# A change to a kernel

A Trainium2 kernel in raw Bass. Each change is traced through the code before it is run; then its result is given, and at the end why.

## The inputs

From the reference program:

~~~python
kernel_name = 'mk_flamingo_gated_d2_seqx_r4_040c79'
~~~

The reference program's inputs, by name, type and shape:

~~~text
x: float32 [2, 1024, 256]
ctx_768: float32 [2, 154, 192]
g_xattn: float32 [2]
g_ffn: float32 [2]
L0_xattn_Wq: float32 [256, 1024]
L0_xattn_Wk: float32 [192, 1024]
L0_xattn_Wv: float32 [192, 1024]
L0_xattn_Wo: float32 [1024, 256]
L0_xattn_bo: float32 [256]
L0_ffn_W1: float32 [8, 256, 1024]
L0_ffn_b1: float32 [8, 1024]
L0_ffn_W2: float32 [8, 512, 256]
L0_ffn_b2: float32 [8, 256]
L0_ffn_Wr: float32 [256, 8]
L0_ffn_br: float32 [8]
L1_xattn_Wq: float32 [256, 1024]
L1_xattn_Wk: float32 [192, 1024]
L1_xattn_Wv: float32 [192, 1024]
L1_xattn_Wout: float32 [1024, 256]
L1_xattn_bout: float32 [256]
L1_ffn_cn_w1: float32 [256, 256]
L1_ffn_cn_b1: float32 [256]
L1_ffn_cn_w2: float32 [256, 128]
L1_ffn_cn_b2: float32 [128]
L1_ffn_cn_w3: float32 [128, 64]
L1_ffn_cn_b3: float32 [64]
L1_ffn_cn_w4: float32 [64, 1]
L1_ffn_cn_b4: float32 [1]
L1_ffn_gc_w1: float32 [256, 128]
L1_ffn_gc_b1: float32 [128]
L1_ffn_gc_w2: float32 [128, 64]
L1_ffn_gc_b2: float32 [64]
L1_ffn_gc_w3: float32 [64, 1]
L1_ffn_gc_b3: float32 [1]
L1_ffn_adaptive_range: float32 [1]
~~~

## The kernel

This version passes the check below. Parts that the changes do not touch are left out, as marked.

~~~python
from contextlib import ExitStack
import numpy as np
import concourse.bass as bass
from concourse import mybir
F32 = mybir.dt.float32
U32 = mybir.dt.uint32
ALU = mybir.AluOpType
ACT = mybir.ActivationFunctionType
AX = mybir.AxisListType
P = 128
EPS = 1e-5
class Attention:
    def __init__(self, index, heads_per_step, keys, remainder_width, scale, bodies):
        self.index = index
# ... lines 15 to 21 left out
        self.scale = scale
# ... lines 23 to 25 left out
def flamingo(nc, t_in, out):
    B, S, D = t_in["x"].shape
    T = B * S
    NT = T // P
    DK = D // P
    _, NKEY, DC = t_in["ctx_768"].shape
    CK = DC // 2
    KEYS = B * NKEY
    INNER = t_in["L0_xattn_Wq"].shape[1]
    NC = INNER // P
    E, _, H2 = t_in["L0_ffn_W1"].shape
    H = H2 // 2
    HK = H // P
# ... lines 39 to 45 left out
    TOP = 2
    SLOTS = (TOP * T + E * (P - 1)) // P
    SLOTS += SLOTS % 2
    with ExitStack() as ctx:
        def sb(name, shape, dt=F32):
            return ctx.enter_context(nc.sbuf_tensor(name, shape, dt))
        sems = {}
        def sem(name):
            if name not in sems:
                sems[name] = ctx.enter_context(nc.semaphore(name))
            return sems[name]
        banks = ctx.enter_context(nc.psum_tensor("banks", [P, 8, 512], F32))
        x = sb("x", [P, NT, D])
        ident = sb("ident", [P, P])
        gates = sb("gates", [P, 4])
        stats = sb("stats", [P, NT, 6])
        mean_var = sb("mean_var", [P, NT, 2])
# ... lines 63 to 66 left out
        rstd = sb("rstd", [P, NT])
        xn = sb("xn", [P, D])
        x_biased = sb("x_biased", [P, 2, D])
        xT = sb("xT", [P, 2, DK, P])
        gated_bo = sb("gated_bo", [P, D])
        ctxT = sb("ctxT", [CK, 2, KEYS])
        ctx_rem1 = sb("ctx_rem1", [CK, 2, P])
        BLK = 4 * P
        NB = T // BLK
        CYCLES = 3
        ones = sb("ones", [P, P])
        before = sb("before", [P, P])
# ... lines 79 to 83 left out
            def part(self, n, pattern="p n -> p n", rows=P, dt=F32, **dims):
                view = self.buffer[0:rows, self.at:self.at + n]
                self.at += n
                if dt != F32:
                    view = view.bitcast(dt)
                return view.rearrange(pattern, **dims) if dims else view
        reg_a = Region("region_a", 2 * NC * 308 + 2 * NC * 3 * P + 6 * 640 + 4 * NC * P)
        K0 = reg_a.part(2 * NC * 308, "p (b c n) -> p b c n", b=2, c=NC)
        V = reg_a.part(2 * NC * 3 * P, "p (b c i n) -> p b c i n", b=2, c=NC, i=3)
# ... lines 93 to 100 left out
        reg_a.at = 0
# ... lines 102 to 104 left out
        reg_a.at = 0
# ... lines 106 to 108 left out
        twist = reg_a.part(4 * D * NB, "p (t d) -> p t d", d=D)
        reg_b = Region("region_b", 8704)
# ... lines 111 to 114 left out
        reg_b.at = 0
        xn_all = reg_b.part(NT * D, "p (t d) -> p t d", t=NT)
        xg = reg_b.part(2 * D, "p (r d) -> p r d", r=2)
        xgT = reg_b.part(2 * D, "p (r k n) -> p r k n", r=2, k=DK)
        y_slot = reg_b.part(2 * D, "p (r d) -> p r d", r=2)
        a_act = reg_b.part(2 * H, "p (r n) -> p r n", r=2)
# ... lines 121 to 126 stand in the diff
            at[0] += n
            return view.rearrange(pattern, **dims) if dims else view
        cur = late(NT * D, "p (t d) -> p t d", t=NT)
        curT = late(NB * DK * BLK, "p (j k n) -> p j k n", j=NB, k=DK)
        cw1 = late(DK * 256, "p (k n) -> p k n", k=DK)
# ... lines 132 to 134 left out
        gw1 = late(DK * 128, "p (k n) -> p k n", k=DK)
        gw2, gw3 = late(64), late(1, rows=64)
        gb1, gb2, gb3 = late(1), late(1, rows=64), late(1)
        reach = late(1)
        gw3_wide = late(P, rows=64)
        mean_sb = late(4, "p (k b) -> p k b", k=DK)
        g1, g2, g3 = late(2), late(2, rows=64), late(2)
        half_b4, half_gb3 = late(1), late(1)
# ... lines 143 to 148 stand in the diff
        Wr = sb("Wr", [P, DK, E])
        br = sb("br", [P, E])
        logits = sb("logits", [P, NT, E])
        top = sb("top", [P, NT, 8])
        top_at = sb("top_at", [P, NT, 8], U32)
# ... lines 154 to 160 left out
        slot_f = sb("slot_f", [P, TOP, NT])
        slot = sb("slot", [P, TOP, NT], U32)
        slot_now = sb("slot_now", [P, 2, TOP], U32)
        weight = sb("weight", [P, 4, NT])
        tiles_cmp = sb("tiles_cmp", [P, E, NT])
        tiles_of = sb("tiles_of", [P, E])
        tiles_end = sb("tiles_end", [P, E])
# ... lines 168 to 180 stand in the diff
        sums = sb("sums", [P, 2, 4])
        recip = sb("recip", [P, 2, 4])
        kmean = sb("kmean", [P, NC])
        scores = banks[:, 0:4, :].rearrange("p (r u) n -> p r u n", r=2)
# ... lines 185 to 188 left out
        def finals(eng, *names_counts):
            for name, count in names_counts:
                eng.wait_ge(sem(name), count)
        def load_keys_values(eng, layer):
            for w, dst, name in (("Wk", Wk, "wk_in"), ("Wv", Wv, "wv_in")):
                src = t_in[f"L{layer}_xattn_{w}"].rearrange("(k p) n -> p k n", p=CK)
# ... lines 195 to 200 left out
            eng.dma_start(gated_bo[:], t_in[n + bo].partition_broadcast(P)).then_inc(sem("bo_in"), 16)
# ... lines 202 to 215 left out
            pe.wait_ge(sem("wk_in"), 16 * (L.index + 1))
# ... lines 217 to 276 left out
        def pe_scores(pe, L, s, g, r, b):
            for u in range(2):
                K = K0[:, b, 2 * g + u, :] if L.index == 0 else K1[:, 2 * g + u, :]
# ... lines 280 to 347 left out
                                pe.wait_ge(sem("y_done"), t0 + t - 1)
# ... lines 349 to 360 left out
                                pe.wait_ge(sem("y_done"), t0 + t - 1)
# ... lines 362 to 384 left out
            pe.wait_ge(sem("y_done"), t0 + NT - 1)
            pe_out(pe, 1)
        def stats_of(dve, t, which, slot=None):
            into = stats[:, t, :] if slot is None else loop_stats[:, slot, :]
            dve.bn_stats(into, tile_of(x, t)).then_inc(sem(f"stats_{which}"), 1)
        def aggregate(dve, t, which, count, signal=True, slot=None):
# ... lines 391 to 396 left out
        def pool_rstd(pool, t, n, which, count, slot=None):
# ... lines 398 to 405 left out
        OUT = NT - 1
        def tile_of(buf, t):
            if isinstance(t, int):
                return buf[:, t, :]
            return buf[:, bass.ds(t, 1), :].rearrange("p a d -> p (a d)")
        def column_of(buf, t):
            return buf[:, t:t + 1] if isinstance(t, int) else buf[:, bass.ds(t, 1)]
# ... lines 413 to 423 left out
        def dve_attention(dve, L):
# ... lines 425 to 487 left out
                                         x_biased[:, r, :], ALU.mult, ALU.add).then_inc(sem("y_done"), 1)
            def emit(i, first, last, before, batch, after):
                for r in range(2):
                    t = 2 * i + r
                    t_first, t_last = first and r == 0, last and r == 1
                    for g in range(4):
# ... lines 494 to 496 left out
                            dve.wait_ge(sem("y_done"), t0 + t - 1)
# ... lines 498 to 515 left out
                        if g == 1 and not last:
                            dve.wait_ge(sem("xt_ps"), t0 + t + 2)
                            if L.index == 1:
                                dve.wait_ge(sem("rstd_in"), max(3, t + 2) if isinstance(t, int) else t + 2)
# ... lines 520 to 522 left out
                        if g == 2 and not first:
                            aggregate(dve, t - 2, "out", None, slot=r)
                        if g == 2 and mixing:
# ... lines 526 to 531 stand in the diff
            evacuate_probsT(STEPS - 1, 1)
            evacuate_o(STEPS - 2, 2, 1)
            evacuate_o(STEPS - 1, 3, 1)
            add_y(NT - 1, 1)
            for t in (NT - 2, NT - 1):
                dve.wait_ge(sem("y_done"), t0 + t + 1)
# ... lines 538 to 566 left out
            def emit(i, first, last, before, batch, after):
                for r in range(2):
                    t = 2 * i + r
                    t_first, t_last = first and r == 0, last and r == 1
                    for g in range(4):
                        s = 4 * t + g
                        if not (t_last and g == 3):
                            if not (t_first and g == 0):
                                act.wait_ge(sem("p_norm"), s0 + s)
                            exponentials((g + 1) % 4, s + 1)
                        if not (t_first and g == 0):
                            evacuate_probsT(s - 1, (g - 1) % 2)
                        if not t_last:
                            if g == 0:
                                evacuate_xT(t + 1, 1 - r)
                            if g == 1:
                                evacuate_q(t + 1, 1 - r, 0)
                            if g == 2:
                                evacuate_q(t + 1, 1 - r, 1)
# ... lines 586 to 600 left out
        def pool_attention(pool, L):
            t0, s0 = NT * L.index, STEPS * L.index
            def emit(i, first, last, before, batch, after):
                for r in range(2):
                    t = 2 * i + r
                    for g in range(4):
                        s = 4 * t + g
                        pool.wait_ge(sem("recip_ready"), s0 + s + 1)
                        gathering = L.index == 1 and (not isinstance(t, int) or t + 5 < NT)
                        if g == 1 and gathering:
                            pool.wait_ge(sem("slot_now_ready"), t + 6)
                        if not (first and r == 0 and g < 2):
                            pool.wait_ge(sem("pt_ps"), s0 + s - 1)
                        pr = probs[:, g % 2, :].rearrange("p (j n) -> p j n", j=L.hs)
                        whole = normed[:, g % 2, 0:512].rearrange("p (j n) -> p j n", j=L.hs)
                        rest = normed[:, g % 2, 512:640].rearrange("p (j n) -> p j n", j=L.hs)
                        rc = recip[:, g % 2, 0:L.hs].unsqueeze(2)
                        split = L.chunks * P
                        pool.tensor_tensor(whole, pr[:, :, 0:split], rc.broadcast_to([P, L.hs, split]), ALU.mult)
                        pool.tensor_tensor(rest, pr[:, :, split:L.width], rc.broadcast_to([P, L.hs, L.rw]),
                                           ALU.mult).then_inc(sem("p_norm"), 1)
                        if L.index == 1 and g == 0 and (not isinstance(t, int) or 1 <= t <= NT - 4):
                            pool_rstd(pool, t + 3, 1, "in", t + 3, slot=3 - r)
                        if g == 0 and gathering:
                            slots_now(pool, t + 5, 1 - r, t + 4)
                        if g == 1 and gathering:
                            gather(pool, t + 5, 1 - r)
                        if g == 3 and not first:
                            pool_rstd(pool, t - 2, 1, "out", OUT * L.index + t - 1, slot=r)
                        if g == 2:
                            pool.wait_ge(sem("xn_ready"), t0 + t + 1)
                            if not first:
                                pool.wait_ge(sem("y_done"), t0 + t - 1)
# ... lines 634 to 641 stand in the diff
            pool_rstd(pool, NT - 2, 2, "out", OUT * (L.index + 1))
        def pe_routing(pe):
            pe.wait_ge(sem("wr_in"), 32)
            pe.wait_ge(sem("y_done"), NT)
            for n in range(NT + 3):
                if n < NT:
                    pe.wait_ge(sem("xe_ready"), n + 1)
                    if n >= 4:
                        pe.wait_ge(sem("xet_sb"), n - 3)
                    for k in range(DK):
                        mm = pe.transpose(banks[:, n % 4, k * P:(k + 1) * P], xn_all[:, n, k * P:(k + 1) * P], ident[:])
                    mm.then_inc(sem("xet_ps"), 1)
                if n >= 3:
                    t = n - 3
                    pe.wait_ge(sem("xet_sb"), t + 1)
                    for k in range(DK):
                        mm = pe.matmul(misc_ps[:, t * E:(t + 1) * E], xeT[:, t % 4, k, :], Wr[:, k, :],
                                       start=(k == 0), stop=(k == DK - 1), skip_group_check=True)
                    mm.then_inc(sem("logit_ps"), 1)
            pe.wait_ge(sem("either_ready"), 1)
# ... lines 662 to 667 stand in the diff
                steps[0] += 1
                ins.then_inc(sem("route_step"), 1)
                dve.wait_ge(sem("route_step"), steps[0])
            dve.wait_ge(sem("rstd_out"), OUT)
            for t in range(NT):
                dve.tensor_scalar(xn_all[:, t, :], x[:, t, :], mean_var[:, t, 0:1], rstd[:, t:t + 1],
                                  ALU.subtract, ALU.mult).then_inc(sem("xe_ready"), 1)
            dve.wait_ge(sem("logit_ps"), NT)
            link(dve.tensor_tensor(logits[:], misc_ps[:, 0:NT * E].rearrange("p (t e) -> p t e", t=NT),
                                   br[:, :].unsqueeze(1).broadcast_to([P, NT, E]), ALU.add))
            for t in range(NT):
                last = dve.max(top[:, t, :], logits[:, t, :])
            link(last)
            for t in range(NT):
                last = dve.max_index(top_at[:, t, :], top[:, t, :], logits[:, t, :])
# ... lines 683 to 685 left out
            for c in range(TOP):
                last = dve.tensor_tensor(chosen[:, c], iota_e[:].unsqueeze(1).broadcast_to([P, NT, E]),
                                         top_atf[:, :, c].unsqueeze(2).broadcast_to([P, NT, E]), ALU.is_equal)
            link(last)
            dve.tensor_tensor(either[:], chosen[:, 0], chosen[:, 1], ALU.add).then_inc(sem("either_ready"), 1)
            dve.wait_ge(sem("rank_ps"), 1)
            link(dve.tensor_copy(totals[:], banks[:, 5, 0:NT * E].rearrange("p (t e) -> p t e", t=NT)))
            for e in range(E):
                last = dve.tensor_tensor_scan(upto[:, :, e], ones[:, 0:NT], totals[:, :, e], 0.0, ALU.mult, ALU.add)
            link(last)
            link(dve.tensor_tensor(tiles_cmp[:], upto[:, NT - 1, :].unsqueeze(2).broadcast_to([P, E, NT]),
# ... lines 697 to 703 stand in the diff
            link(dve.tensor_tensor(tiles_base[:], tiles_end[:], tiles_of[:], ALU.subtract))
            link(dve.tensor_tensor(place_i[:], upto[:], totals[:], ALU.subtract))
            link(dve.tensor_tensor(place[:], place_i[:], banks[:, 4, 0:NT * E].rearrange("p (t e) -> p t e", t=NT), ALU.add))
            link(dve.scalar_tensor_tensor(place_i[:], tiles_base[:].unsqueeze(1).broadcast_to([P, NT, E]), float(P),
                                          place[:], ALU.mult, ALU.add))
# ... lines 709 to 715 stand in the diff
            link(dve.tensor_scalar_mul(weight[:, 2, :], weight[:, 0, :], gates[:, 2:3]))
            dve.tensor_tensor(weight[:, 3, :], weight[:, 1, :], weight[:, 2, :], ALU.mult).then_inc(sem("weight_ready"), 1)
        def act_routing(act):
            for t in range(NT):
                act.wait_ge(sem("xet_ps"), t + 1)
                if t >= 4:
                    act.wait_ge(sem("logit_ps"), t - 3)
# ... lines 723 to 734 stand in the diff
                emit(i, False, False)
            emit(SLOTS // 2 - 1, False, True)
        def owner_of(eng, j):
# ... lines 738 to 762 stand in the diff
                    mm = pe.transpose(misc_ps[:, k * P:(k + 1) * P], xg[:, r, k * P:(k + 1) * P], ident[:])
                mm.then_inc(sem("xgt_ps"), 1)
            def hidden(e, r, part):
                for k in range(DK):
                    w = W1[:, bass.ds(e, 1), k, part * H:(part + 1) * H].rearrange("p a n -> p (a n)")
                    mm = pe.matmul(banks[:, 2 * r + part, :], xgT[:, r, k, :], w, start=(k == 0), stop=(k == DK - 1))
                mm.then_inc(sem("hg_ps" if part else "ha_ps"), 1)
# ... lines 770 to 776 left out
            def emit(i, first, last):
                for r in range(2):
                    j = 2 * i + r
                    final = last and r == 1
                    if not final:
                        e_next = owner_of(pe, j + 1)
                        pe.wait_ge(sem("xgt_sb"), j + 2)
                        if not (first and r == 0):
                            pe.wait_ge(sem("a_read"), j)
                        hidden(e_next, 1 - r, 0)
                    pe.wait_ge(sem("act_ready"), j + 1)
                    if not first:
                        pe.wait_ge(sem("at_sb"), j - 1)
                    for k in range(HK):
                        mm = pe.transpose(banks[:, 4 + r, k * P:(k + 1) * P], a_act[:, r, k * P:(k + 1) * P], ident[:])
                    mm.then_inc(sem("at_ps"), 1)
                    if not final:
                        if not (first and r == 0):
                            pe.wait_ge(sem("g_read"), j)
                        hidden(e_next, 1 - r, 1)
                    if not last:
                        turn_x(j + 2, i + 1, r)
                    e = owner_of(pe, j)
                    pe.wait_ge(sem("at_sb"), j + 1)
                    if not (first and r == 0):
                        pe.wait_ge(sem("ey_sb"), j)
                    for k in range(HK):
                        w = W2[:, bass.ds(e, 1), k, :].rearrange("p a n -> p (a n)")
                        mm = pe.matmul(o_ps[:, 0:D], actT[:, r, k, :], w, start=(k == 0), stop=(k == HK - 1))
                    mm.then_inc(sem("ey_ps"), 1)
# ... lines 807 to 809 left out
                act.wait_ge(sem("xgt_ps"), j + 1)
# ... lines 811 to 817 left out
            def emit(i, first, last):
                for r in range(2):
                    j = 2 * i + r
                    act.wait_ge(sem("at_ps"), j + 1)
                    if not first:
                        act.wait_ge(sem("ey_ps"), j - 1)
                    act.copy(actT[:, r], banks[:, 4 + r, :].rearrange("p (k n) -> p k n", k=HK)).then_inc(sem("at_sb"), 1)
                    if not (last and r == 1):
                        silu(j + 1, 1 - r)
                    if not last:
                        evacuate_x(j + 2, r)
            slot_bodies(act, emit)
        def dve_experts(dve):
# ... lines 831 to 845 left out
            def emit(i, first, last):
                for r in range(2):
                    j = 2 * i + r
                    if not (last and r == 1):
                        inputs(j + 1, 1 - r, not (first and r == 0))
                    e = owner_of(dve, j)
                    dve.wait_ge(sem("ey_ps"), j + 1)
                    if not first:
                        dve.wait_ge(sem(f"ey_out{r}"), 16 * i)
                    dve.tensor_tensor(y_slot[:, r], o_ps[:, 0:D], b2[:, bass.ds(e, 1), :].rearrange("p a n -> p (a n)"),
# ... lines 856 to 867 stand in the diff
            def ld(dst, src):
                eng.dma_start(dst, src).then_inc(sem("coupling_in"), 16)
            ld(cw1, t_in[n + "cn_w1"].rearrange("(k p) n -> p k n", p=P))
# ... lines 871 to 876 left out
            for m in range(2):
                ld(cb1[:, m:m + 1], t_in[n + "cn_b1"][m * P:(m + 1) * P].unsqueeze(1))
            for dst, src in ((cb2, "cn_b2"), (cb3, "cn_b3"), (gb1, "gc_b1"), (gb2, "gc_b2")):
                ld(dst, t_in[n + src].unsqueeze(1))
# ... lines 881 to 1000 stand in the diff
            with pool.Fori(0, CYCLES) as c:
                for j in range(NB):
                    tiles = slice(4 * j, 4 * j + 4)
                    pool.wait_ge(sem("coef_ready"), NB * c + j + 1)
                    for h in range(2):
                        src = slice(128, 256) if h == 0 else slice(0, 128)
# ... lines 1007 to 1010 left out
                    p.then_inc(sem("twist_ready"), 1)
        @block.sync
        def _(sp):
            xs = t_in["x"].rearrange("b s d -> (b s) d").rearrange("(t p) d -> p t d", p=P)
            c2 = t_in["ctx_768"].rearrange("b s d -> (b s) d")
            sp.dma_start(ctx_rows[:, 0:2], c2[0:256].rearrange("(r p) d -> p r d", p=P)).then_inc(sem("ctx_in"), 16)
            sp.dma_start(ctx_rows[0:KEYS - 256, 2], c2[256:KEYS]).then_inc(sem("ctx_in"), 16)
            sp.dma_start(x[:, 0:4], xs[:, 0:4]).then_inc(sem("x_first"), 16)
            load_keys_values(sp, 0)
            for name, g in (("g_xattn", 0), ("g_ffn", 2)):
                sp.dma_start(gates[:, g:g + 2], t_in[name].partition_broadcast(P)).then_inc(sem("gates_in"), 16)
            load_attention(sp, 0)
# ... lines 1023 to 1033 stand in the diff
                         .rearrange("p (e n) -> p e n", e=E)).then_inc(sem("b12_in"), 16)
            sp.dma_start(W2[:], t_in["L0_ffn_W2"].rearrange("e (k p) n -> p e k n", p=P)).then_inc(sem("w2_in"), 16)
            sp_experts(sp)
            for r in range(2):
                sp.wait_ge(sem(f"ey_out{r}"), 16 * (SLOTS // 2))
# ... lines 1039 to 1041 left out
            for j in range(NB):
                sp.wait_ge(sem("x_final"), j + 1)
                sp.dma_start(outs[:, 4 * j:4 * j + 4], x[:, 4 * j:4 * j + 4]).then_inc(sem("stored"), 16)
            sp.wait_ge(sem("stored"), 16 * NB)
        @block.gpsimd
# ... lines 1047 to 1062 stand in the diff
            pool.wait_ge(sem("ident_zero"), 1)
            pool.affine_select(out=ident[:], in_=ident[:], compare_op=ALU.not_equal, fill=1.0, base=0,
                               pattern=[[-1, P]], channel_multiplier=1).then_inc(sem("ident_ready"), 1)
# ... lines 1066 to 1080 stand in the diff
            for r in range(2):
                pool.wait_ge(sem(f"ey_out{r}"), 16 * (SLOTS // 2))
            for t in range(5):
# ... lines 1084 to 1086 left out
                if t == 1:
                    pool.memset(probs, 0.0).then_inc(sem("pads_zero"), 1)
                    pool.wait_ge(sem("bo_in"), 32)
                    pool.tensor_tensor(gated_bo[:], gated_bo[:], gates[:, 1:2].broadcast_to([P, D]), ALU.mult)\
                        .then_inc(sem("gbo_ready"), 1)
                    pool.wait_ge(sem("gbo_ready"), 2)
# ... lines 1093 to 1097 left out
            act.activation(gates[:], gates[:], ACT.Tanh).then_inc(sem("gates_ready"), 1)
# ... lines 1099 to 1159 left out
~~~

## The check

Each version is built for the chip and then run in the instruction-level simulator with its race detector on. The run must end, and the outputs must be finite and agree with the reference within bounds. A version can fail by a data race, a semaphore race, a deadlock, NaN or inf, wrong values, a read of memory that it has not written, or a refusal by the build. The simulator fills memory that was never written with NaN and refuses most reads of bytes that still belong to an earlier tile.

## Change 1, to the kernel above

~~~diff
--- before.py
+++ after.py
@@ -121,6 +121,16 @@
         g_act = reg_b.part(2 * H, "p (r n) -> p r n", r=2)
         xeT = reg_b.buffer[:, reg_b.at - 4 * H:reg_b.at - 4 * H + 4 * D].rearrange("p (r k n) -> p r k n", r=4, k=DK)
         actT = reg_b.part(2 * H, "p (r k n) -> p r k n", r=2, k=HK)
+        F16 = mybir.dt.float16
+        reg_b.at = NT * D
+        in_row = reg_b.part(TOP * NT * P // 2, "p (q m) -> p q m", dt=F16, q=TOP * NT)
+        numbered = reg_b.part(TOP * NT * SLOTS // 2, "p (q j) -> p q j", dt=F16, q=TOP * NT)
+        in_tile = reg_b.part(TOP * NT * SLOTS, "p (q j) -> p q j", q=TOP * NT)
+        reg_b.at = 6 * INNER + NC * D
+        iota_s = reg_b.part(SLOTS)
+        slot_start = reg_b.part(SLOTS)
+        iota_row = reg_b.part(P)
+        token_id = reg_b.part(NT)
         at = [0]
         def late(n, pattern="p n -> p n", rows=P, **dims):
             view = w1_region[0:rows, at[0]:at[0] + n]
@@ -143,6 +153,8 @@
         slope = late(2)
         level = late(4, "p (q b) -> p q b", q=2)
         level_part = late(2)
+        block_sum = late(DK * NB, "p (k j) -> p k j", k=DK)
+        mean_sum = late(4, "p (k b) -> p k b", k=DK)
         tf = late(NT)
         y_pair = late(4 * D, "p (r i d) -> p r i d", r=2, i=2)
         coef = late(NT * 4, "p (t q) -> p t q", t=NT)
@@ -168,13 +180,17 @@
         tiles_base = sb("tiles_base", [P, E])
         iota_e = sb("iota_e", [P, E])
         iota_t = sb("iota_t", [P, NT])
-        iota_s = sb("iota_s", [1, SLOTS])
+        slot_part = sb("slot_part", [P, 2, TOP, NT])
+        slot_low = sb("slot_low", [P, TOP, NT], U32)
+        token_of = sb("token_of", [P, SLOTS + 1], U32)
+        token_now = sb("token_now", [P, 2], U32)
         owner_cmp = xT.ap().rearrange("p r k n -> p (r k n)")[0:1, 0:SLOTS * E].rearrange("p (s e) -> p s e", s=SLOTS)
         owner_f = sb("owner_f", [1, SLOTS])
         owner = sb("owner", [1, SLOTS], mybir.dt.int32)
-        zeros = x_biased[:, 0, :]
-        x_slots = nc.dram_tensor("x_slots", [SLOTS * P, D], F32, kind="Internal").ap()
+        xn_rows = nc.dram_tensor("xn_rows", [T, D], F32, kind="Internal").ap()
         y_slots = nc.dram_tensor("y_slots", [SLOTS * P, D], F32, kind="Internal").ap()
+        row_of = slot_part[:, 0].rearrange("p c t -> p (c t)")
+        start_of = slot_part[:, 1].rearrange("p c t -> p (c t)")
         negmax = sb("negmax", [P, 2, 4])
         bias1 = sb("bias1", [P, 2, 4])
         shifted = sb("shifted", [P, 2, 4])
@@ -526,6 +542,11 @@
                             stats_of(dve, t + 4, "in", slot=2 + r)
                         if g == 3 and not t_first:
                             add_y(t - 1, 1 - r)
+                        if L.index == 1 and isinstance(t, int) and t >= NT - 5 and g < 3:
+                            early = 3 * (t - (NT - 5)) + g
+                            if early <= t - 3:
+                                dve.wait_ge(sem("rstd_out"), OUT + early + 1)
+                                first_cur(dve, early)
                         if g == 3 and mixing:
                             aggregate(dve, t + 4, "in", None, slot=2 + r)
             bodies(dve, L, emit)
@@ -634,8 +655,14 @@
                             pool.tensor_tensor(x_biased[:, r, :], tile_of(x, t), gated_bo[:],
                                                ALU.add).then_inc(sem("xb_ready"), 1)
             if L.index == 0:
+                pool.wait_ge(sem("eps_ready"), 1)
                 pool_rstd(pool, 0, 4, "in", 1)
+                pool.wait_ge(sem("gates_ready"), 1)
+                pool.wait_ge(sem("bo_in"), 16)
+                pool.tensor_tensor(gated_bo[:], gated_bo[:], gates[:, 0:1].broadcast_to([P, D]), ALU.mult)\
+                    .then_inc(sem("gbo_ready"), 1)
                 pool_rstd(pool, 4, NT - 4, "in", 2)
+                pool.wait_ge(sem("gbo_ready"), 1)
             else:
                 pool_rstd(pool, 0, 4, "in", 3)
             bodies(pool, L, emit)
@@ -662,6 +689,13 @@
             pe.matmul(banks[:, 4, 0:NT * E], before[:], either.rearrange("p t e -> p (t e)"), start=True, stop=True)
             pe.matmul(banks[:, 5, 0:NT * E], ones[:], either.rearrange("p t e -> p (t e)"), start=True, stop=True)\
                 .then_inc(sem("rank_ps"), 1)
+            pe.wait_ge(sem("numbered_ready"), 1)
+            for n in range(TOP * NT):
+                if n % 8 == 0:
+                    pe.wait_ge(sem("in_row_ready"), n // 8 + 1)
+                mm = pe.matmul(banks[:, 6, 0:SLOTS], in_row[:, n, :], numbered[:, n, :], start=(n == 0),
+                               stop=(n == TOP * NT - 1))
+            mm.then_inc(sem("token_ps"), 1)
         def dve_routing(dve):
             steps = [0]
             def link(ins):
@@ -697,7 +731,7 @@
                                    iota_t[:].unsqueeze(1).broadcast_to([P, E, NT]), ALU.is_gt))
             link(dve.tensor_reduce(tiles_of[:], tiles_cmp[:], AX.X, ALU.add))
             link(dve.tensor_tensor_scan(tiles_end[:], ones[:, 0:E], tiles_of[:], 0.0, ALU.mult, ALU.add))
-            link(dve.tensor_tensor(owner_cmp, iota_s[:].unsqueeze(2).broadcast_to([1, SLOTS, E]),
+            link(dve.tensor_tensor(owner_cmp, iota_s[0:1, :].unsqueeze(2).broadcast_to([1, SLOTS, E]),
                                    tiles_end[0:1, :].unsqueeze(1).broadcast_to([1, SLOTS, E]), ALU.is_ge))
             link(dve.tensor_reduce(owner_f[:], owner_cmp, AX.X, ALU.add))
             dve.tensor_scalar(owner[:], owner_f[:], float(E - 1), None, ALU.min).then_inc(sem("owner_ready"), 1)
@@ -709,7 +743,23 @@
             for c in range(TOP):
                 link(dve.tensor_tensor(place[:], chosen[:, c], place_i[:], ALU.mult))
                 link(dve.tensor_reduce(slot_f[:, c, :], place[:], AX.X, ALU.add))
-            dve.tensor_copy(slot[:], slot_f[:]).then_inc(sem("slot_ready"), 1)
+            link(dve.tensor_copy(slot[:], slot_f[:]))
+            link(dve.tensor_scalar(slot_low[:], slot[:], P - 1, None, ALU.bitwise_and))
+            link(dve.tensor_copy(slot_part[:, 0], slot_low[:]))
+            link(dve.tensor_tensor(slot_part[:, 1], slot_f[:], slot_part[:, 0], ALU.subtract))
+            link(dve.tensor_tensor(in_tile, slot_start.unsqueeze(1).broadcast_to([P, TOP * NT, SLOTS]),
+                                   start_of.unsqueeze(2).broadcast_to([P, TOP * NT, SLOTS]), ALU.is_equal))
+            for c in range(TOP):
+                n = slice(c * NT, (c + 1) * NT)
+                last = dve.tensor_tensor(numbered[:, n], in_tile[:, n],
+                                         token_id.unsqueeze(2).broadcast_to([P, NT, SLOTS]), ALU.mult)
+            last.then_inc(sem("numbered_ready"), 1)
+            for n in range(0, TOP * NT, 8):
+                dve.tensor_tensor(in_row[:, n:n + 8], iota_row.unsqueeze(1).broadcast_to([P, 8, P]),
+                                  row_of[:, n:n + 8].unsqueeze(2).broadcast_to([P, 8, P]), ALU.is_equal)\
+                    .then_inc(sem("in_row_ready"), 1)
+            dve.wait_ge(sem("token_ps"), 1)
+            dve.tensor_copy(token_of[:, 0:SLOTS], banks[:, 6, 0:SLOTS]).then_inc(sem("token_ready"), 1)
             dve.wait_ge(sem("margin_exp"), 1)
             link(dve.tensor_scalar_add(weight[:, 2, :], weight[:, 1, :], 1.0))
             link(dve.reciprocal(weight[:, 0, :], weight[:, 2, :]))
@@ -723,12 +773,6 @@
                 act.copy(xeT[:, t % 4], banks[:, t % 4, 0:D].rearrange("p (k n) -> p k n", k=DK)).then_inc(sem("xet_sb"), 1)
             act.wait_ge(sem("margin_ready"), 1)
             act.activation(weight[:, 1, :], weight[:, 0, :], ACT.Exp).then_inc(sem("margin_exp"), 1)
-        def pool_scatter(pool):
-            pool.wait_ge(sem("slot_ready"), 1)
-            for t in range(NT):
-                for c in range(TOP):
-                    pool.indirect_dma_start(out=x_slots, out_offset=bass.IndirectOffsetOnAxis(ap=slot[:, c, t:t + 1], axis=0),
-                                            in_=xn_all[:, t, :], in_offset=None).then_inc(sem("scattered"), 16)
         def slot_bodies(eng, emit):
             emit(0, True, False)
             with eng.Fori(1, SLOTS // 2 - 1) as i:
@@ -738,25 +782,19 @@
             return eng.value_load(owner[0:1, j:j + 1] if isinstance(j, int) else owner[0:1, bass.ds(j, 1)],
                                   min_val=0, max_val=E - 1)
         def sp_experts(sp):
-            xs = x_slots.rearrange("(j p) d -> p j d", p=P)
             ys = y_slots.rearrange("(j p) d -> p j d", p=P)
-            sp.wait_ge(sem("scattered"), 16 * TOP * NT)
-            for r in range(2):
-                sp.dma_start(xg[:, r], xs[:, r]).then_inc(sem(f"xg_in{r}"), 16)
+            sp.wait_ge(sem("xn_stored"), 16)
             load_keys_values(sp, 1)
             def emit(i, first, last):
                 for r in range(2):
                     j = 2 * i + r
-                    if not last:
-                        sp.wait_ge(sem("xgt_ps"), j + 1)
-                        sp.dma_start(xg[:, r], tile_of(xs, j + 2)).then_inc(sem(f"xg_in{r}"), 16)
                     sp.wait_ge(sem("ey_sb"), j + 1)
                     sp.dma_start(tile_of(ys, j), y_slot[:, r]).then_inc(sem(f"ey_out{r}"), 16)
             slot_bodies(sp, emit)
         def pe_experts(pe):
             pe.wait_ge(sem("w1_in"), 16)
             pe.wait_ge(sem("owner_ready"), 1)
-            pe.wait_ge(sem("slot_ready"), 1)
+            pe.wait_ge(sem("token_ready"), 1)
             def turn_x(j, i, r):
                 pe.wait_ge(sem(f"xg_in{r}"), 16 * (i + 1))
                 for k in range(DK):
@@ -856,12 +894,34 @@
                                       ALU.add).then_inc(sem("ey_sb"), 1)
             slot_bodies(dve, emit)
         def pool_experts(pool):
+            def tokens_now(j, r):
+                pool.tensor_copy(token_now[:, r:r + 1], column_of(token_of, j)).then_inc(sem("token_now_ready"), 1)
+            def gather_x(r):
+                pool.indirect_dma_start(out=xg[:, r, :], out_offset=None, in_=xn_rows,
+                                        in_offset=bass.IndirectOffsetOnAxis(ap=token_now[:, r:r + 1], axis=0))\
+                    .then_inc(sem(f"xg_in{r}"), 16)
+            pool.wait_ge(sem("token_ready"), 1)
+            for j in range(2):
+                tokens_now(j, j)
+            pool.wait_ge(sem("xn_stored"), 16)
+            for j in range(2):
+                pool.wait_ge(sem("token_now_ready"), j + 1)
+                gather_x(j)
+            pool.wait_ge(sem("xg_in0"), 16)
+            tokens_now(2, 0)
             def emit(i, first, last):
                 for r in range(2):
                     j = 2 * i + r
+                    if not last:
+                        pool.wait_ge(sem("xgt_ps"), j + 1)
+                        pool.wait_ge(sem("token_now_ready"), j + 3)
                     pool.wait_ge(sem("silu_done"), j + 1)
                     pool.wait_ge(sem("g_read"), j + 1)
                     pool.tensor_tensor(a_act[:, r, :], a_act[:, r, :], g_act[:, r, :], ALU.mult).then_inc(sem("act_ready"), 1)
+                    if not last:
+                        gather_x(r)
+                        pool.wait_ge(sem(f"xg_in{1 - r}"), 16 * (i + 1 + r))
+                        tokens_now(j + 3, 1 - r)
             slot_bodies(pool, emit)
         def load_coupling(eng):
             n = "L1_ffn_"
@@ -881,120 +941,160 @@
             for dst, src in ((cb4, "cn_b4"), (gb3, "gc_b3"), (reach, "adaptive_range")):
                 ld(dst, t_in[n + src].partition_broadcast(P))
         LOADS = 16
+        ORDER = [("turn", 0), ("turn", 1), ("l1", 0), ("turn", 2), ("l1", 1), ("turn", 3), ("l2", 0), ("l1", 2),
+                 ("l2", 1), ("l3", 0), ("l1", 3), ("l2", 2), ("l3", 1), ("l4", 0), ("l2", 3), ("l3", 2), ("l4", 1),
+                 ("l3", 3), ("l4", 2), ("l4", 3)]
+        def cycles(eng, emit):
+            emit(0)
+            with eng.Fori(1, CYCLES) as c:
+                emit(c)
         def pe_coupling(pe):
-            pe.wait_ge(sem("cur_ready"), NB)
-            pe.wait_ge(sem("coupling_in"), 16 * LOADS)
-            for k in range(DK):
-                for b in range(B):
-                    for t in range(NT // B):
-                        mm = pe.matmul(banks[:, 0, 2 * k + b:2 * k + b + 1], cur[:, b * NT // B + t, k * P:(k + 1) * P],
-                                       ones[:, 0:1], start=(t == 0), stop=(t == NT // B - 1))
-            mm.then_inc(sem("mean_ps"), 1)
-            pe.wait_ge(sem("mean_sb"), 1)
-            for k in range(DK):
-                mm = pe.matmul(banks[:, 1, 0:2], gw1[:, k, :], mean_sb[:, k, :], start=(k == 0), stop=(k == DK - 1))
-            mm.then_inc(sem("g_ps"), 1)
-            pe.wait_ge(sem("g_sb"), 1)
-            pe.matmul(banks[0:64, 2, 0:2], gw2, g1, start=True, stop=True).then_inc(sem("g_ps"), 1)
-            pe.wait_ge(sem("g_sb"), 2)
-            pe.wait_ge(sem("gw3_wide_ready"), 1)
-            pe.matmul(banks[:, 3, 0:2], gw3_wide, g2, start=True, stop=True).then_inc(sem("g_ps"), 1)
-            pe.wait_ge(sem("g_sb"), 3)
-            with pe.Fori(0, CYCLES) as c:
-                for j in range(NB):
-                    pe.wait_ge(sem("cur_ready"), NB * c + j + 1)
+            def stage(kind, j, c):
+                if kind == "turn":
+                    if isinstance(c, int):
+                        pe.wait_ge(sem("cur_first"), 4 * j + 4)
+                    else:
+                        pe.wait_ge(sem("cur_ready"), NB * (c - 1) + j + 1)
                     for k in range(DK):
                         for t in range(4):
                             mm = pe.transpose(banks[:, 2 * j + k, t * P:(t + 1) * P],
                                               cur[:, 4 * j + t, k * P:(k + 1) * P], ident[:])
                     mm.then_inc(sem("turn_ps"), 1)
-                for j in range(NB):
+                elif kind == "l1":
                     pe.wait_ge(sem("turn_sb"), NB * c + j + 1)
                     for m in range(2):
                         for k in range(DK):
                             mm = pe.matmul(banks[:, 2 * j + m, :], cw1[:, k, m * P:(m + 1) * P], curT[:, j, k, :],
                                            start=(k == 0), stop=(k == DK - 1))
                     mm.then_inc(sem("l1_ps"), 1)
-                for j in range(NB):
+                elif kind == "l2":
                     pe.wait_ge(sem("l1_sb"), NB * c + j + 1)
                     for k in range(2):
                         mm = pe.matmul(banks[:, 2 * j, :], cw2[:, k, :], h1T[:, j, k, :], start=(k == 0), stop=(k == 1))
                     mm.then_inc(sem("l2_ps"), 1)
-                for j in range(NB):
+                elif kind == "l3":
                     pe.wait_ge(sem("l2_sb"), NB * c + j + 1)
                     pe.matmul(banks[0:64, 2 * j + 1, :], cw3, h2T[:, j, :], start=True, stop=True).then_inc(sem("l3_ps"), 1)
-                for j in range(NB):
+                else:
                     pe.wait_ge(sem("l3_sb"), NB * c + j + 1)
                     for t in range(4):
                         mm = pe.matmul(banks[:, 2 * j, t:t + 1], h3T[0:64, j, t * P:(t + 1) * P], cw4, start=True, stop=True)
                     mm.then_inc(sem("l4_ps"), 1)
+            def global_layer(n):
+                o = banks[:, 2 * NB - 1, 2 * n:2 * n + 2]
+                if n == 0:
+                    pe.wait_ge(sem("mean_sb"), 1)
+                    for k in range(DK):
+                        mm = pe.matmul(o, gw1[:, k, :], mean_sb[:, k, :], start=(k == 0), stop=(k == DK - 1))
+                elif n == 1:
+                    pe.wait_ge(sem("g_sb"), 1)
+                    mm = pe.matmul(o[0:64], gw2, g1, start=True, stop=True)
+                else:
+                    pe.wait_ge(sem("g_sb"), 2)
+                    pe.wait_ge(sem("gw3_wide_ready"), 1)
+                    mm = pe.matmul(o, gw3_wide, g2, start=True, stop=True)
+                mm.then_inc(sem("g_ps"), 1)
+            pe.wait_ge(sem("coupling_in"), 16 * LOADS)
+            def emit(c):
+                for kind, j in ORDER:
+                    if isinstance(c, int) and (kind, j) in AFTER:
+                        global_layer(AFTER.index((kind, j)))
+                    if isinstance(c, int) and (kind, j) == ("l1", NB - 1):
+                        pe.wait_ge(sem("g_sb"), 3)
+                    stage(kind, j, c)
+            cycles(pe, emit)
+        AFTER = [("l1", 2), ("l2", 1), ("l3", 0)]
         def act_coupling(act):
             act.wait_ge(sem("coupling_in"), 16 * LOADS)
             act.wait_ge(sem("halves_ready"), 1)
-            for n, (dst, src, bias) in enumerate(((g1, banks[:, 1, 0:2], gb1), (g2, banks[0:64, 2, 0:2], gb2))):
+            def global_layer(n):
+                dst, rows, bias = ((g1, P, gb1), (g2, 64, gb2), (g3, P, half_gb3))[n]
+                src = banks[0:rows, 2 * NB - 1, 2 * n:2 * n + 2]
                 act.wait_ge(sem("g_ps"), n + 1)
-                act.activation(dst, src, ACT.Gelu, bias=bias).then_inc(sem("g_sb"), 1)
-            act.wait_ge(sem("g_ps"), 3)
-            act.activation(g3, banks[:, 3, 0:2], ACT.Tanh, bias=half_gb3, scale=0.5).then_inc(sem("g_sb"), 1)
-            with act.Fori(0, CYCLES) as c:
-                for j in range(NB):
+                if n < 2:
+                    act.activation(dst, src, ACT.Gelu, bias=bias).then_inc(sem("g_sb"), 1)
+                else:
+                    act.activation(dst, src, ACT.Tanh, bias=bias, scale=0.5).then_inc(sem("g_sb"), 1)
+            def stage(kind, j, c):
+                if kind == "turn":
+                    act.wait_ge(sem("turn_ps"), NB * c + j + 1)
+                    if isinstance(c, int):
+                        for k in range(DK):
+                            a = act.activation(curT[:, j, k, :], banks[:, 2 * j + k, :], ACT.Copy,
+                                               accum_out=block_sum[:, k, j:j + 1])
+                    else:
+                        a = act.copy(curT[:, j], banks[:, 2 * j:2 * j + 2, :])
+                    a.then_inc(sem("turn_sb"), 1)
+                elif kind == "l1":
                     act.wait_ge(sem("l1_ps"), NB * c + j + 1)
                     for m in range(2):
                         a = act.activation(h1T[:, j, m, :], banks[:, 2 * j + m, :], ACT.Gelu, bias=cb1[:, m:m + 1])
                     a.then_inc(sem("l1_sb"), 1)
-                for j in range(NB):
+                elif kind == "l2":
                     act.wait_ge(sem("l2_ps"), NB * c + j + 1)
                     act.activation(h2T[:, j, :], banks[:, 2 * j, :], ACT.Gelu, bias=cb2).then_inc(sem("l2_sb"), 1)
-                for j in range(NB):
+                elif kind == "l3":
                     act.wait_ge(sem("l3_ps"), NB * c + j + 1)
                     act.activation(h3T[0:64, j, :], banks[0:64, 2 * j + 1, :], ACT.Gelu, bias=cb3).then_inc(sem("l3_sb"), 1)
-                for j in range(NB):
+                else:
                     act.wait_ge(sem("l4_ps"), NB * c + j + 1)
                     act.activation(tf[:, 4 * j:4 * j + 4], banks[:, 2 * j, 0:4], ACT.Tanh, bias=half_b4,
                                    scale=0.5).then_inc(sem("tf_ready"), 1)
+            def emit(c):
+                for kind, j in ORDER:
+                    if isinstance(c, int) and (kind, j) in AFTER:
+                        global_layer(AFTER.index((kind, j)))
+                    stage(kind, j, c)
+            cycles(act, emit)
+        def first_cur(dve, t):
+            dve.tensor_scalar(tile_of(cur, t), tile_of(x, t), column_of(mean_var[:, :, 0], t), column_of(rstd, t),
+                              ALU.subtract, ALU.mult).then_inc(sem("cur_first"), 1)
         def dve_coupling(dve):
+            dve.wait_ge(sem("rstd_out"), 2 * OUT)
+            for t in (NT - 3, NT - 2, NT - 1):
+                first_cur(dve, t)
             dve.wait_ge(sem("coupling_in"), 16 * LOADS)
             dve.tensor_scalar_mul(half_b4, cb4, 0.5)
             dve.tensor_scalar_mul(half_gb3, gb3, 0.5).then_inc(sem("halves_ready"), 1)
             dve.tensor_scalar_mul(slope[:, 0:1], reach, 0.3)
             dve.tensor_scalar_mul(slope[:, 1:2], reach, -0.3)
             dve.tensor_copy(gw3_wide, gw3.broadcast_to([64, P])).then_inc(sem("gw3_wide_ready"), 1)
-            dve.wait_ge(sem("rstd_out"), 2 * OUT)
-            with dve.Fori(0, NB) as j:
-                for t in range(4):
-                    n = dve.tensor_scalar(tile_of(cur, 4 * j + t), tile_of(x, 4 * j + t),
-                                          column_of(mean_var[:, :, 0], 4 * j + t), column_of(rstd, 4 * j + t),
-                                          ALU.subtract, ALU.mult)
-                n.then_inc(sem("cur_ready"), 1)
-            dve.wait_ge(sem("mean_ps"), 1)
-            dve.tensor_scalar_mul(mean_sb, banks[:, 0, 0:4].rearrange("p (k b) -> p k b", k=DK), 1.0 / S)\
-                .then_inc(sem("mean_sb"), 1)
+            dve.wait_ge(sem("turn_sb"), NB)
+            sums_of = block_sum.rearrange("p k (b j) -> p k b j", b=B)
+            dve.tensor_reduce(mean_sum, sums_of, AX.X, ALU.add).then_inc(sem("level_step"), 1)
+            dve.wait_ge(sem("level_step"), 1)
+            dve.tensor_scalar_mul(mean_sb, mean_sum, 1.0 / S).then_inc(sem("mean_sb"), 1)
             dve.wait_ge(sem("g_sb"), 3)
             dve.tensor_scalar(level_part, g3, reach, 0.7, ALU.mult, ALU.mult).then_inc(sem("level_step"), 1)
-            dve.wait_ge(sem("level_step"), 1)
+            dve.wait_ge(sem("level_step"), 2)
             dve.tensor_scalar(level[:, 0, :], level_part, 1.0, 0.1, ALU.mult, ALU.add)
             dve.tensor_scalar(level[:, 1, :], level_part, -1.0, -0.1, ALU.mult, ALU.add).then_inc(sem("level_step"), 1)
-            dve.wait_ge(sem("level_step"), 2)
-            with dve.Fori(0, CYCLES) as c:
-                for j in range(NB):
-                    dve.wait_ge(sem("turn_ps"), NB * c + j + 1)
-                    dve.tensor_copy(curT[:, j], banks[:, 2 * j:2 * j + 2, :]).then_inc(sem("turn_sb"), 1)
-                for j in range(NB):
-                    b = j // (NB // B)
-                    tiles = slice(4 * j, 4 * j + 4)
-                    dve.wait_ge(sem("tf_ready"), NB * c + j + 1)
-                    t2 = tf[:, tiles].unsqueeze(2).broadcast_to([P, 4, 2])
-                    dve.tensor_scalar(coef[:, tiles, 0:4:3], t2, slope[:, 0:1], level[:, 0, b:b + 1], ALU.mult, ALU.add)
-                    dve.tensor_scalar(coef[:, tiles, 1:3], t2, slope[:, 1:2], level[:, 1, b:b + 1], ALU.mult, ALU.add)\
-                        .then_inc(sem("coef_ready"), 1)
-                for j in range(NB):
-                    tiles = slice(4 * j, 4 * j + 4)
-                    dve.wait_ge(sem("twist_ready"), NB * c + j + 1)
-                    dve.tensor_tensor(cur[:, tiles, :], cur[:, tiles, :], twist[:, tiles, :], ALU.add)\
-                        .then_inc(sem("cur_ready"), 1)
+            dve.wait_ge(sem("level_step"), 3)
+            def coefficients(j, c):
+                b = j // (NB // B)
+                tiles = slice(4 * j, 4 * j + 4)
+                dve.wait_ge(sem("tf_ready"), NB * c + j + 1)
+                t2 = tf[:, tiles].unsqueeze(2).broadcast_to([P, 4, 2])
+                dve.tensor_scalar(coef[:, tiles, 0:4:3], t2, slope[:, 0:1], level[:, 0, b:b + 1], ALU.mult, ALU.add)
+                dve.tensor_scalar(coef[:, tiles, 1:3], t2, slope[:, 1:2], level[:, 1, b:b + 1], ALU.mult, ALU.add)\
+                    .then_inc(sem("coef_ready"), 1)
+            def update(j, c):
+                tiles = slice(4 * j, 4 * j + 4)
+                dve.wait_ge(sem("twist_ready"), NB * c + j + 1)
+                dve.tensor_tensor(cur[:, tiles, :], cur[:, tiles, :], twist[:, tiles, :], ALU.add)\
+                    .then_inc(sem("cur_ready"), 1)
+            def emit(c):
+                coefficients(0, c)
+                coefficients(1, c)
+                update(0, c)
+                coefficients(2, c)
+                coefficients(3, c)
+                for j in range(1, NB):
+                    update(j, c)
+            cycles(dve, emit)
             for j in range(NB):
                 tiles = slice(4 * j, 4 * j + 4)
-                dve.wait_ge(sem("cur_ready"), NB * CYCLES + j + 1)
+                dve.wait_ge(sem("cur_ready"), NB * (CYCLES - 1) + j + 1)
                 dve.scalar_tensor_tensor(x[:, tiles, :], cur[:, tiles, :], gates[:, 3:4], x[:, tiles, :],
                                          ALU.mult, ALU.add).then_inc(sem("x_final"), 1)
         def pool_coupling(pool):
@@ -1023,11 +1123,9 @@
             sp.dma_start(x[:, 4:NT], xs[:, 4:NT]).then_inc(sem("x_rest"), 16)
             sp.dma_start(Wr[:], t_in["L0_ffn_Wr"].rearrange("(k p) e -> p k e", p=P)).then_inc(sem("wr_in"), 16)
             sp.dma_start(br[:], t_in["L0_ffn_br"].partition_broadcast(P)).then_inc(sem("wr_in"), 16)
-            sp.wait_ge(sem("zeros_ready"), 1)
-            sp.dma_start(x_slots.rearrange("(j p) d -> p j d", p=P),
-                         zeros.unsqueeze(1).broadcast_to([P, SLOTS, D])).then_inc(sem("zero_filled"), 16)
             sp.dma_start(W1, t_in["L0_ffn_W1"].rearrange("e (k p) n -> p e k n", p=P)).then_inc(sem("w1_in"), 16)
-            sp.wait_ge(sem("y_done"), NT)
+            sp.wait_ge(sem("xe_ready"), NT)
+            sp.dma_start(xn_rows.rearrange("(t p) d -> p t d", p=P), xn_all).then_inc(sem("xn_stored"), 16)
             sp.dma_start(b1[:], t_in["L0_ffn_b1"].rearrange("e n -> (e n)").partition_broadcast(P)
                          .rearrange("p (e n) -> p e n", e=E)).then_inc(sem("b12_in"), 16)
             sp.dma_start(b2[:], t_in["L0_ffn_b2"].rearrange("e n -> (e n)").partition_broadcast(P)
@@ -1047,16 +1145,19 @@
         def _(pool):
             pool.memset(ident[:], 0.0).then_inc(sem("ident_zero"), 1)
             pool.memset(ones[:], 1.0).then_inc(sem("ones_ready"), 1)
-            pool.memset(zeros, 0.0).then_inc(sem("zeros_ready"), 1)
             pool.iota(iota_e[:], [[1, E]], base=0, channel_multiplier=0, allow_small_or_imprecise_dtypes=True)
             pool.iota(iota_t[:], [[P, NT]], base=0, channel_multiplier=0, allow_small_or_imprecise_dtypes=True)
-            pool.iota(iota_s[:], [[1, SLOTS]], base=0, channel_multiplier=0, allow_small_or_imprecise_dtypes=True)\
+            pool.iota(iota_s, [[1, SLOTS]], base=0, channel_multiplier=0, allow_small_or_imprecise_dtypes=True)
+            pool.iota(slot_start, [[P, SLOTS]], base=0, channel_multiplier=0, allow_small_or_imprecise_dtypes=True)
+            pool.iota(iota_row, [[1, P]], base=0, channel_multiplier=0, allow_small_or_imprecise_dtypes=True)
+            pool.iota(token_id, [[P, NT]], base=0, channel_multiplier=1, allow_small_or_imprecise_dtypes=True)\
                 .then_inc(sem("iota_ready"), 1)
             pool.wait_ge(sem("ones_ready"), 1)
             pool.affine_select(out=before[:], in_=ones[:], compare_op=ALU.is_gt, fill=0.0, base=0,
                                pattern=[[1, P]], channel_multiplier=-1).then_inc(sem("before_ready"), 1)
             pool.memset(zero_eps[:, 0:1], 0.0)
             pool.memset(zero_eps[:, 1:2], EPS)
+            pool.memset(token_of[:, SLOTS:], 0)
             pool.memset(minus_half[:], -0.5).then_inc(sem("eps_ready"), 1)
             pool.memset(ctx_rem, 0.0)
             pool.memset(ctx_rem1[:], 0.0).then_inc(sem("rem_zero"), 1)
@@ -1066,15 +1167,7 @@
             pool.memset(K0, 0.0)
             pool.memset(V, 0.0).then_inc(sem("kv_zero"), 1)
             pool.memset(probs, 0.0).then_inc(sem("pads_zero"), 1)
-            pool.wait_ge(sem("eps_ready"), 1)
-            pool.wait_ge(sem("gates_ready"), 1)
-            pool.wait_ge(sem("bo_in"), 16)
-            pool.tensor_tensor(gated_bo[:], gated_bo[:], gates[:, 0:1].broadcast_to([P, D]), ALU.mult)\
-                .then_inc(sem("gbo_ready"), 1)
-            pool.wait_ge(sem("gbo_ready"), 1)
-            pool.wait_ge(sem("zero_filled"), 16)
             pool_attention(pool, L0)
-            pool_scatter(pool)
             pool_experts(pool)
             pool.wait_ge(sem("ey_sb"), SLOTS)
             pool.memset(V[:, 0], 0.0).then_inc(sem("kv_zero"), 1)
~~~

### Trace

1. The diff, in order.
   - `reg_b` gains `in_row`, `numbered`, `in_tile` at `NT * D`, and `iota_s`, `slot_start`, `iota_row`, `token_id` at `6 * INNER + NC * D`.
   - `late` gains `block_sum`, `mean_sum`. New tensors are `slot_part`, `slot_low`, `token_of`, `token_now`. `x_slots` and `zeros` go; `xn_rows` comes.
   - DVE attention calls `first_cur` early. Pool's first `gated_bo` product moves after one `pool_rstd`.
   - PE routing adds 2·NT fp16 matmuls into bank 6 (`token_ps`). DVE builds their operands and `token_of`.
   - `pool_scatter` goes, and with it `slot_ready` and `scattered`. Pool gathers `xg` from `xn_rows`. `sp_experts` waits on `xn_stored`.
   - Coupling is reordered by `ORDER`; the global layers move to bank 7; the first cycle is peeled.
   - SP stores `xn_all` after `xe_ready`. The iotas and a memset of `token_of` are added.

2. Sizes. `DK = 2` and D = 256 follow from two k blocks in `xT` (`evacuate_q` aside). `K0[:, b, 2 * g + u, :]` with g up to 3 gives NC = 8 and INNER = 1024. With NT = 16 and H = 512, the expert parts of `reg_b` sum to 4096 + 3·512 + 3·1024 = 8704, exactly the region. So these sizes fit the constants.

3. Do the new views of `reg_b` collide? With E = 8, SLOTS = (4096 + 1016)//128 = 39, rounded to 40. `in_row` is 4096..6144, `numbered` 6144..6784, `in_tile` 6784..8064. The iotas start at 6144 + 2048 = 8192 and end at 8416, below 8704. `xeT` is 5632..6656 and overlaps `in_row`, but DVE passed `dve.wait_ge(sem("logit_ps"), NT)` first. `actT` (7680..8704) is written only behind `token_ready`. No clash.

4. Is the token matmul exact and legal? Both operands are fp16, the output is fp32, and ids reach 2047, exact in fp16. Each slot receives one nonzero product; an empty slot gives token 0. Row m of slot j is selected by `row_of` and `start_of`, whose sum is the slot. `in_row_ready` reaches 4 for 32 matmuls, matching `n // 8 + 1`. Bank 6 may be `misc_ps`; the logits were read by DVE before `numbered_ready`, and `turn_x` waits for `token_ready`.

5. Pool gathers. Before `emit`, `token_now_ready` is 3. At j = 0 the wait is 3; then `gather_x(0)` fetches tile 2, `xg_in1 >= 16` passes, and `tokens_now(3, 1)` makes 4. At j = 1 the wait is 4, `gather_x(1)` fetches tile 3, then `xg_in0 >= 32` is tile 2's gather. For general i, r = 0 waits 16(i + 1) and r = 1 waits 16(i + 2), both right. The last trip that is not `last` has j = SLOTS − 3 and reads column SLOTS, filled by `pool.memset(token_of[:, SLOTS:], 0)`. `xg[r]` is reused only after `xgt_ps >= j + 1`, which also orders PE's earlier wait on `xg_in`. Sound.

6. Early `first_cur`. t = 11 gives tiles 0, 1, 2; t = 12 gives 3 to 5; 13 gives 6 to 8; 14 gives 9 to 11; 15 gives 12 only. Then `dve_coupling` does 13, 14, 15, for 16 increments in order. Tile 12 at t = 15, g = 0 needs `rstd_out` OUT + 13, which Pool gives at t = 14, g = 3; that needs recips and an aggregate already issued, and `pt_ps`, `xn_ready` and `y_done` counts reached before then. Runtime t must stay below 11 because `gathering` assumes t + 5 < NT for it. No cycle.

7. Coupling. Does bank 7 get shared badly? `global_layer(0)` waits for `mean_sb`, which follows `turn_sb >= NB`, so the bank 7 transposes were evacuated. `l1` of block 3 waits for `g_sb >= 3`. ACT meets `AFTER` entries at the same places as PE, and turn 3 precedes them all. `cur_ready` for c = 1 waits 1 to 4, for c = 2 waits 5 to 8, and the final wait is 9 to 12 of 12. The count agrees. `level_step` runs 1, 2, 3, matching its waits.

8. Removed waits. `scattered` at 16·TOP·NT stood before `load_keys_values(sp, 1)`. It followed `slot_ready`, thus DVE's wait on `logit_ps`, thus every PE transpose out of `xn_all`. The replacement is `sp.wait_ge(sem("xn_stored"), 16)`. What does that order? The store follows `sp.wait_ge(sem("xe_ready"), NT)`, and `xe_ready` is raised by DVE's writes alone, with no PE wait between them.

9. Does `load_keys_values` write where PE reads? It fills Wk and Wv. The printed offset `6 * INNER + NC * D` is the end of the attention weights in `reg_b`: 2·INNER each for Wk, Wv and Wq, plus NC·D for Wo. In the passing kernel, this load runs while the experts use 4096..8704, so Wk and Wv must sit in 0..4096. That is exactly `xn_all`. The line placing them is left out, but the passing order leaves that place only.

10. Is PE done by then? PE's tile n waits `xe_ready >= n + 1` and, from n = 4, `xet_sb >= n - 3`. The last read, n = 15, needs ACT's twelfth evacuation. DVE can have raised `xe_ready` to 16 while PE is still at tile 5. SP then stores, issues b1, b2 and W2 (no printed waits between them), passes `xn_stored` = 16 and issues the DMA into 0..4096. Nothing printed on SP waits for `xet_ps`, `logit_ps`, `owner_ready` or `token_ready`.

11. Does time close it? The 2 MiB store needs several microseconds, and the transposes may usually finish first. That is no order: only a semaphore wait holds back the later DMA. The Trainium skill's overview says the engines are independent and are tied only by semaphores. The body of `load_keys_values` is partly left out, though it is shared with layer 0, where no such wait could apply. The store itself is safe, since its completion is waited for.

12. Other removed waits: `y_done` on SP is implied by `xe_ready`, which follows `rstd_out >= OUT`. Pool's later reads of `slot` follow `token_ready`. `zeros` has no printed user left. SBUF grows by about 400 bytes; the total cannot be formed.

13. Weighing: gathers, token matmul and coupling hold. The one open pair is PE's read of `xn_all` in `pe_routing` against SP's DMA write of the layer 1 key and value weights. A detector that goes by ordering should report it; one that only sees overlap in time might not. The forecast is a data race.

Verdict before the run: it fails with a data race (chance of passing: 38 in 100).

### Result

The version failed with a data race.

~~~text
RaceCondition: Single-core race (core 0)
WRITE(region_b) without proper synchronization with prior op READ(region_b) which is PE instruction #1287, but this WRITE is only synchronized with PE instructions through #1286. The current op is SDMA packets on HWDGE queue of SP (qSPDynamicHW) engines 0,1,2,3,4,5,6,7,8,9,10,11,12,13,14,15 (#18 on engine 0).
Prior Instruction I-6158 :  PE Matmult wait:S[xe_ready]>=1 out=[dt.float32@banks_set:[[4096, 128], [1, 128]]] in=[dt.float32@ident_set:[[128, 128], [1, 128]], dt.float32@region_b_set:[[8704, 128], [1, 128]]] start_tensor_calc=True stop_tensor_calc=True is_transpose=True tile_size=(128, 128) tile_position=(0, 0) 
Current Instruction I-72 :  SP DMACopy wait:S[xn_stored]>=16 out=[dt.float32@region_b_set:[[8704, 96], [1024, 2], [1, 1024]]] in=[dt.float32@in_L1_xattn_Wk_set:[[1024, 96], [98304, 2], [1, 1024]]] queue=qSPDynamicHW mode=Copy oob_is_err=True cce_op=AluOpType.bypass single_packet=False ant_dge_precooked=True  update:S[wk_in]+=16
~~~

## Trying a fix

Steps 8 to 10 found this fault: I-6158 is a PE transpose out of `xn_all`, and I-72 is SP's `L1_xattn_Wk` load, held only by `xn_stored`. The load needs all NT transposes finished; `xet_ps` at NT counts exactly those reads, and covers the Wv load too.

~~~diff
--- before.py
+++ after.py
@@ -785,4 +785,5 @@
             ys = y_slots.rearrange("(j p) d -> p j d", p=P)
             sp.wait_ge(sem("xn_stored"), 16)
+            sp.wait_ge(sem("xet_ps"), NT)
             load_keys_values(sp, 1)
             def emit(i, first, last):
~~~

PE raises `xet_ps` once per tile on the last transpose, so the count ends at NT and covers every read of `xn_all`. PE's transposes need nothing that SP issues after this point, so no cycle arises. The remaining risk is a fault that the first one hid, most likely in the early `first_cur` calls or in the banks of the reordered coupling, whose neighbours are partly left out. Passing is still the likelier outcome. Chance of passing: 83 in 100.

The patched version passed the check.

The run confirms the cure under the simulator's ordering check; the patched version was not run on a chip. The added wait stands before the whole of `load_keys_values(sp, 1)`, so both weight loads follow the last tile's transposes. What it gives up is the overlap of those loads with unfinished transposes. The gathers, token matmul and coupling passed only as parts of the whole, so no single hunk of them is proven alone.

## Why change 1 failed

A completed DMA that read a buffer does not free it from another engine's read that the DMA's issuer had not waited for, directly or through other engines; that read must also be ordered before the reuse, for example by a semaphore wait on it or through other engines' waits. The rule comes from the message and from the Trainium skill's overview, where engines are tied only by semaphores.

Before the change, SP's wait on `scattered` protected this load: the scatter waited for `slot_ready`, which followed DVE's `dve.wait_ge(sem("logit_ps"), NT)`. The skill's TensorE page says that matmuls complete in program order, so one increment on the last transpose of each tile is enough.

A chip has the same gap. A late PE would transpose weights as tokens and spoil the logits, though the time taken by the 2 MiB store may often hide it (not run).

The trace in hindsight. The forecast was right, and steps 8 to 10 decided it. Two statements are false. Step 2 takes `DK = 2` from `xT`, but the 2 in `[P, 2, DK, P]` counts buffers. The value itself is right, since `curT[:, j]` is filled from the two banks `banks[:, 2 * j:2 * j + 2, :]`. Step 4 says that each slot receives one nonzero product, but the slots of token 0 receive none, since its id is 0; their sum is still the right id. Recounted: 4096 + 1536 + 3072 = 8704, 16 early and late `first_cur` calls, `cur_ready` ending at 12, and the twelfth `xet_sb` for the last tile all agree. Step 9 placed `Wk` and `Wv` by inference from left-out lines; the message confirms the place for `Wk` only so far as two rows of 1024 in `region_b` that conflict with the transpose. Step 3 took E = 8, which the printed shape of `L0_ffn_W1` gives. Step 13's doubt about the detector is settled: it goes by ordering. The message also answers step 11's doubt about the left-out body, since the `Wk` load carries only the wait on `xn_stored`. The patched version leaves the gathers, token matmul and coupling unchanged, which supports steps 4 to 7 in this check.

To carry over. When a change removes a stage and its semaphore, list every access that the old wait ordered, directly or indirectly, before a later write reuses the buffer. The completion of one reader, here the store, does not release the bytes while another engine, here PE, still reads them.
